# A change to a kernel

A Trainium2 kernel in Tile. Each change is traced through the code before it is run; then its result is given, and at the end why.

## The inputs

From the reference program:

~~~python
kernel_name = 'mk_gnn_ffn_d2_gnn_r8_2027c5'
~~~

The reference program's inputs, by name, type and shape:

~~~text
x: float32 [1250, 512]
src: int32 [41250]
dst: int32 [41250]
L0_gnn_wc: float32 [512, 512]
L0_gnn_wn: float32 [512, 512]
L0_gnn_bias: float32 [512]
L0_ffn_ln_g: float32 [512]
L0_ffn_ln_b: float32 [512]
L0_ffn_Wq: float32 [512, 512]
L0_ffn_Wk: float32 [512, 512]
L0_ffn_Wv: float32 [512, 512]
L0_ffn_Wo: float32 [512, 512]
L0_ffn_qn_g: float32 [64]
L0_ffn_kn_g: float32 [64]
L0_ffn_gate_W: float32 [512, 8]
L0_ffn_gate_b: float32 [8]
L0_ffn_W1: float32 [8, 512, 256]
L0_ffn_b1: float32 [8, 256]
L0_ffn_W2: float32 [8, 256, 512]
L0_ffn_b2: float32 [8, 512]
L1_gnn_W_self: float32 [512, 512]
L1_gnn_W_neigh: float32 [512, 512]
L1_gnn_bias: float32 [512]
L1_gnn_gamma: float32 [512]
L1_gnn_beta: float32 [512]
L1_ffn_pos_w: float32 [512, 1, 3]
L1_ffn_pos_b: float32 [512]
L1_ffn_qkv_w: float32 [1536, 512]
L1_ffn_qkv_b: float32 [1536]
L1_ffn_wo_w: float32 [512, 512]
L1_ffn_wo_b: float32 [512]
~~~

## The kernel

This version passes the check below. Parts that the changes do not touch are left out, as marked.

~~~python
from contextlib import ExitStack
import concourse.bass as bass
import concourse.tile as tile
from concourse import bass_isa, mybir
from concourse._compat import with_exitstack
from concourse.bass import ds
from concourse.masks import make_identity
F32 = mybir.dt.float32
F16 = mybir.dt.float16
BF16 = mybir.dt.bfloat16
F32R = mybir.dt.float32r
U16 = mybir.dt.uint16
# ... lines 13 to 16 left out
N = 1250
P = 125
T = N // P
D = 512
K = D // 128
H = 8
# ... lines 23 to 26 left out
NCK = NE // P
GC = 10
G = NCK // GC
# ... lines 30 to 33 left out
BANK = 50
# ... lines 35 to 40 left out
def tile_general(ctx: ExitStack, tc: tile.TileContext, a: dict, out: bass.AP):
# ... lines 42 to 44 left out
    keep = ctx.enter_context(tc.tile_pool(name="keep", bufs=1))
    wpool = ctx.enter_context(tc.tile_pool(name="wpool", bufs=3))
    work = ctx.enter_context(tc.tile_pool(name="work", bufs=2))
    def span(t0, t1):
        return slice(t0 * P, t1 * P)
    def load_w(w, name):
        t = wpool.tile([128, K, D], F32, tag="w", name=name)
        nc.sync.dma_start(t, w.rearrange("(k p) f -> p k f", p=128))
        return t
# ... lines 54 to 62 left out
        nc.scalar.dma_start(t, bass.AP(tensor=v.tensor, offset=v.offset, ap=[[0, P], [1, n]]))
# ... lines 64 to 68 left out
    X = keep.tile([P, T, D], F32, name="X")
# ... lines 70 to 73 left out
    with (
        tc.tile_pool(name="edges", bufs=1) as ix,
        tc.tile_pool(name="onehot", bufs=4) as oh,
        tc.tile_pool(name="ps_adj", bufs=2, space=PSUM) as ps_adj,
    ):
# ... lines 79 to 89 left out
        w_q = load_w(a["Wq"], "w_q")
# ... lines 91 to 99 left out
        bias1 = row(a["bias1"], "bias1")
# ... lines 101 to 104 left out
        qk_b = cols(a["qk_b"], "qk_b")
        v_b = row(a["v_b"], "v_b")
        wo_b = row(a["wo_b"], "wo_b")
# ... lines 108 to 137 left out
        below = ix.tile([G, T], F32, name="below")
        nc.vector.tensor_scalar(live, low, d_max, None, op0=ALU.is_le)
        nc.vector.tensor_scalar(below, low, float(P), d_min, op0=ALU.add, op1=ALU.is_gt)
# ... lines 141 to 155 left out
        for m in range(T):
            begin = nc.values_load(limits[0:1, 0, m : m + 1], min_val=0, max_val=NCK - GC)
            end = nc.values_load(limits[0:1, 1, m : m + 1], min_val=0, max_val=NCK)
# ... lines 159 to 180 left out
    def ps_mm():
        return psum.tile([128, 512], F32, tag="mm", name="ps_mm")
    def ps_tp():
        return psum.tile([128, 512], F32, tag="tp", name="ps_tp", bufs=2)
    def ps_o():
        return psum.tile([128, 512], F32, tag="o", name="ps_o", bufs=2)
    def ps_sm():
        return psum.tile([128, 512], F32, tag="sm", name="ps_sm", bufs=1)
    def norm(dest, x):
        st = work.tile([P, 6], F32, name="st")
        mv = work.tile([P, 2], F32, name="mv")
        rs = work.tile([P, 1], F32, name="rs")
# ... lines 193 to 198 left out
    def transposed(x):
        ps = ps_tp()
        for k in range(K):
            nc.tensor.transpose(ps[:, k * P : (k + 1) * P], x[:, k * 128 : (k + 1) * 128], ident[:P, :P])
        return ps[:, : K * P].rearrange("p (k n) -> p k n", k=K)
    def product(ps, xT, t, w):
        for k in range(K):
            nc.tensor.matmul(ps, xT[:, k, span(t, t + 1)], w[:, k, :], start=(k == 0), stop=(k == K - 1))
    with tc.tile_pool(name="g0", bufs=1) as g0:
        hT = g0.tile([128, K, N], F32, name="hT")
# ... lines 209 to 217 left out
        for t in range(T):
# ... lines 219 to 223 left out
            own = ps_mm()
            product(own[:P], hT, t, w_c)
            agg = ps_o()
# ... lines 227 to 238 left out
        oT = work.tile([128, K, P], F32, tag="xT4", name="oT")
# ... lines 240 to 243 left out
        for t0 in range(0, n_tiles, 4):
# ... lines 245 to 261 left out
    w_k = load_w(a["Wk"], "w_k")
    w_v = load_w(a["Wv"], "w_v")
# ... lines 264 to 266 left out
    with tc.tile_pool(name="qkv0", bufs=1) as qkv0:
        qT = qkv0.tile([128, K, N], F32, name="qT")
        kT = qkv0.tile([128, K, N], F32, name="kT")
        V = qkv0.tile([P, T, D], F32, name="V")
        for t in range(T):
# ... lines 272 to 275 left out
            hT = work.tile([128, K, P], F32, tag="xT4", name="hT_t")
            ps = transposed(h2)
            for k in range(K):
                nc.scalar.activation(hT[:, k, :], ps[:, k, :], AF.Identity,
                                     bias=ln_b[:, k : k + 1], scale=ln_g[:, k : k + 1])
# ... lines 281 to 300 left out
        with tc.tile_pool(name="att0", bufs=2) as at0:
            row_state = {}
            def scores0(i, h):
# ... lines 304 to 321 left out
                nm = at0.tile([P, 1], F32, name="nm")
# ... lines 323 to 336 left out
    with tc.tile_pool(name="moe", bufs=2) as moe:
        gate = moe.tile([P, T, E], F32, name="gate", bufs=1)
        for t in range(T):
# ... lines 340 to 345 left out
            nm = moe.tile([P, 1], F32, name="nm")
# ... lines 347 to 358 left out
        for e in range(E):
            if e + 2 < E:
                experts[e + 2] = load_expert(e + 2)
            elif e + 2 == E:
                w_s = load_w(a["W_self"], "w_s")
            else:
                w_m = load_w(a["W_neigh"], "w_m")
            w1, w2 = experts.pop(e)
            hid = moe.tile([128, FF // 128, N], F32, name="hid")
            for f in range(FF // 128):
                for t0, t1 in CHUNKS:
# ... lines 370 to 375 left out
                    nc.scalar.activation(hid[:, f, span(t0, t1)], ps[:, :n], AF.Gelu_apprx_tanh,
                                         bias=b1[:, c : c + 1])
# ... lines 378 to 385 left out
    with tc.tile_pool(name="g1", bufs=1) as g1, tc.tile_pool(name="adj", bufs=2) as adj:
        w_q = load_w(a["qkv"][:, :D], "w_q1")
        hT = g1.tile([128, K, N], F32, name="hT1")
# ... lines 389 to 396 left out
        for t in range(T):
            at = adj.tile([P, N], F32, name="at")
            nc.gpsimd.tensor_copy(at, ATu[:, t, :])
            deg = work.tile([P, 1], F32, name="rc")
# ... lines 401 to 409 left out
            own = ps_mm()
            product(own[:P], hT, t, w_s)
            agg = ps_o()
# ... lines 413 to 422 left out
    w_k = load_w(a["qkv"][:, D : 2 * D], "w_k1")
    w_v = load_w(a["qkv"][:, 2 * D :], "w_v1")
    with tc.tile_pool(name="qkv1", bufs=1) as qkv1:
        qT = qkv1.tile([128, K, N], F32, name="qT1")
        kT = qkv1.tile([128, K, N], F32, name="kT1")
        V = qkv1.tile([P, T, D], F32, name="V1")
        with tc.tile_pool(name="conv", bufs=1) as conv:
            hT = conv.tile([128, K, N + 2], F32, name="hTp")
            xT = conv.tile([128, K, N], F32, name="xT")
# ... lines 432 to 461 left out
        with tc.tile_pool(name="att1", bufs=2) as at1:
            row_state = {}
            def scores1(i, h):
                if h == 0:
                    sums = work.tile([P, H], F32, name="sums")
                    row_state[i] = (ps_o(), sums)
                sums = row_state[i][1]
                j, b = h // 2, h % 2 * DH
                s = at1.tile([P, N], F32, name="s1")
                for t0, t1 in CHUNKS:
                    ps = ps_mm()
                    nc.tensor.matmul(ps[:P, : (t1 - t0) * P], qT[b : b + DH, j, span(i, i + 1)],
                                     kT[b : b + DH, j, span(t0, t1)], start=True, stop=True)
                    nc.scalar.copy(s[:, span(t0, t1)], ps[:P, : (t1 - t0) * P])
                best = at1.tile([P, TOPK], F32, name="best")
                rest = at1.tile([P, N], F32, name="rest")
                nc.vector.max(out=best[:, 0:8], in_=s)
                nc.vector.match_replace(out=rest, in_to_replace=best[:, 0:8], in_values=s, imm_value=LOWEST)
                nc.vector.max(out=best[:, 8:16], in_=rest)
                nc.vector.match_replace(out=rest, in_to_replace=best[:, 8:16], in_values=rest, imm_value=LOWEST)
                nm = at1.tile([P, 1], F32, name="nm1")
                nc.vector.tensor_scalar(nm, best[:, 0:1], -1.0, None, op0=ALU.mult)
                nc.scalar.activation(s, s, AF.Exp, bias=nm)
                nc.vector.scalar_tensor_tensor(s, rest, LOWEST, s, op0=ALU.is_equal, op1=ALU.mult,
                                               accum_out=sums[:, h : h + 1])
                return s
            def values1(i, h, probs):
                weighted_values(row_state[i][0], h, probs, V, T, at1)
            def finish1(i):
                oT = attention_out(*row_state.pop(i), i)
                ps = ps_sm()
                for k in range(K):
                    nc.tensor.matmul(ps[:P], oT[:, k, :], w_o[:, k, :], start=(k == 0), stop=(k == K - 1))
                nc.vector.tensor_add(X[:, i, :], X[:, i, :], ps[:P])
                nc.sync.dma_start(out[span(i, i + 1), :], X[:, i, :])
# ... lines 497 to 504 left out
def tile_usual(ctx: ExitStack, tc: tile.TileContext, a: dict, out: bass.AP):
    nc = tc.nc
    PSUM = bass.MemoryType.PSUM
    def pool(name, bufs, side="right"):
        p = tc.tile_pool(name=name, bufs=bufs, side=side, reuse_waits="tile")
        return p, p.__enter__()
    def close(*pools):
        for p in pools:
            p.__exit__(None, None, None)
# ... lines 514 to 516 left out
    wpool_pool, wpool = pool("wpool", 3)
    EVEN, ODD = slice(0, DH), slice(DH, 128)
    PAIRS = ((EVEN, ODD), (ODD, EVEN))
    def span(t0, t1):
        return slice(t0 * P, t1 * P)
    def load_w(w, name):
        t = wpool.tile([128, K, D], F32, tag="w", name=name)
        nc.sync.dma_start(t, w.rearrange("(k p) f -> p k f", p=128))
        return t
# ... lines 526 to 534 left out
        nc.sync.dma_start(t, bass.AP(tensor=v.tensor, offset=v.offset, ap=[[0, P], [1, n]]))
# ... lines 536 to 540 left out
    X = keep.tile([P, T, D], F32, name="X")
    atu_pool, atu = pool("atu", 1, "left")
    CT = atu.tile([P, T, N], F16, name="CT")
    deg = keep.tile([P, T], F32, name="deg")
    edges = keep.tile([P, 1], F32, name="edges")
    def stats(pool, x):
        st = pool.tile([P, 6], F32, name="st")
        mv = pool.tile([P, 2], F32, name="mv")
        rs = pool.tile([P, 1], F32, name="rs")
        nc.vector.bn_stats(st, x)
        nc.vector.bn_aggr(mv, st)
        nc.vector.tensor_scalar(rs, mv[:, 1:2], EPS, None, op0=ALU.add)
        nc.vector.reciprocal(rs, rs)
        nc.scalar.sqrt(rs, rs)
        return mv, rs
# ... lines 556 to 584 left out
    qk_b = cols(a["qk_b"], "qk_b")
    w_q = load_w(a["Wq"], "w_q")
# ... lines 587 to 629 left out
    with (
        tc.tile_pool(name="ps_adj", bufs=4, space=PSUM) as ps_adj,
        tc.tile_pool(name="ps_g0", bufs=3, space=PSUM) as ps_g0,
    ):
# ... lines 634 to 663 left out
        def node_stats(t):
            mv, rs = stats(g0t, X[:, t, :])
            hs[t] = (mv, rs)
        def node_norm(t):
            mv, rs = hs[t]
            hs[t] = g0t.tile([P, D], F32, name="h0", bufs=2)
# ... lines 670 to 690 left out
        late, banks, touched, hs, hTs = [], {}, {}, {}, {}
# ... lines 692 to 695 left out
        final = {b: max(c for c in touched if b in touched[c]) for b in range(N // BANK)}
# ... lines 697 to 700 left out
        for r in range(rounds):
# ... lines 702 to 708 left out
            while order and (order[0][0] <= r or r == rounds - 1):
                _, i, t = order.pop(0)
# ... lines 711 to 715 left out
    def ps_mm():
        return psum.tile([128, 512], F32, tag="mm", name="ps_mm")
    def ps_tp(dtype=F32):
        return psum.tile([128, 512 * 4 // mybir.dt.size(dtype)], dtype, tag="tp", name="ps_tp", bufs=2)
    def ps_o():
        return psum.tile([128, 512], F32, tag="o", name="ps_o", bufs=2)
    def ps_sm():
        return psum.tile([128, 512], F32, tag="sm", name="ps_sm", bufs=1)
    def transposed(x):
        ps = ps_tp()
        for k in range(K):
            nc.tensor.transpose(ps[:, k * P : (k + 1) * P], x[:, k * 128 : (k + 1) * 128], ident[:P, :P])
        return ps[:, : K * P].rearrange("p (k n) -> p k n", k=K)
    def product(ps, xT, t, w):
        for k in range(K):
            nc.tensor.matmul(ps, xT[:, k, span(t, t + 1)], w[:, k, :], start=(k == 0), stop=(k == K - 1))
    def summed(ps, ad):
        for n, (t, part) in enumerate((t, part) for t in range(T) for part in (nb_hi, nb_lo)):
            nc.tensor.matmul(ps, ad[:, t, :], part[:, t, :], start=(n == 0), stop=(n == 2 * T - 1))
    w_k = load_w(a["Wk"], "w_k")
    w_v = load_w(a["Wv"], "w_v")
    y_pool, y0 = pool("y0", 1)
    qT = yT = y0.tile([128, K, N], F32, name="yT")
    stacks_pool, stacks_p = pool("stacks", 3)
    work_pool, work = pool("work", 2)
    adj_pool, adj = pool("adj", 2)
    nc.vector.memset(deg, 0.0)
    ads, cnts, hs, hTs = {}, {}, {}, {}
    def adj_turn(t):
        if t >= T:
            return
        ads[t] = adj.tile([P, T, P], F32R, name="ad")
        for h in range(2):
# ... lines 749 to 751 left out
            nc.scalar.copy(ads[t][:, 5 * h : 5 * h + 5, :],
# ... lines 753 to 755 left out
        nc.scalar.activation(junk, CT[:, t, :], AF.Identity, accum_out=cnts[t])
    def adj_sum(t):
        nc.gpsimd.tensor_add(X[:, t, :], X[:, t, :], bias0)
        rc = cnts.pop(t)
# ... lines 760 to 762 left out
        ad = ads.pop(t)
        nc.vector.tensor_reduce(part, ad.bitcast(F32), AX.X, ALU.add)
        nc.vector.tensor_add(deg, deg, part)
        agg = ps_o()
        summed(agg[:P], ad)
        nc.vector.scalar_tensor_tensor(X[:, t, :], agg[:P], rc, X[:, t, :], op0=ALU.mult, op1=ALU.add)
    def norms0(t):
        if t >= T:
            return
        h = work.tile([P, D], F32, name="h")
        norm(h, X[:, t, :])
        hs[t] = work.tile([P, D], F32, name="u")
        norm(hs[t], h)
    def turn0(t):
        if t >= T:
            return
        hT = work.tile([128, K, P], F32, tag="xT4", name="hT_t")
        ps = transposed(hs.pop(t))
        for k in range(K):
            nc.scalar.activation(hT[:, k, :], ps[:, k, :], AF.Identity,
                                 bias=ln_b[:, k : k + 1], scale=ln_g[:, k : k + 1])
        hTs[t] = hT
# ... lines 785 to 792 left out
    close(adj_pool, g0_pool)
    qkv0_pool, qkv0 = pool("qkv0", 1, "left")
    K2 = qkv0.tile([128, H, N], F32R, name="K2")
    V_all = qkv0.tile([128, T * D], F32, name="V")
    V = V_all[:P].rearrange("p (t d) -> p t d", t=T)
    kn_gs = const.tile([128, 1], F32, name="kn_gs")
    nc.vector.tensor_scalar(kn_gs, kn_g, float(DH) ** 0.5, None, op0=ALU.mult)
    def project0(t, w):
        ps = ps_mm()
        product(ps[:P], hTs[t], 0, w)
        sq = work.tile([P, D], F32, name="sq")
        nc.scalar.square(sq, ps[:P])
        ss = work.tile([P, H], F32, name="ss")
        nc.vector.tensor_reduce(ss, sq.rearrange("p (h d) -> p h d", h=H), AX.X, ALU.add)
        nc.vector.tensor_scalar(ss, ss, 1e-12, None, op0=ALU.add)
# ... lines 808 to 810 left out
    def scaled0(ps, ss):
        xn = work.tile([P, H, DH], F32, tag="heads", name="xn")
        nc.vector.tensor_mul(xn, ps[:P].rearrange("p (h d) -> p h d", h=H),
                             ss[:, :, None].to_broadcast([P, H, DH]))
        return xn
    def keep_q0(t, xn):
        nc.vector.tensor_scalar(qT[:, :, span(t, t + 1)], transposed(xn.rearrange("p h d -> p (h d)")),
                                qn_g, None, op0=ALU.mult)
    def keep_k0(t, xn):
        ps = transposed(xn.rearrange("p h d -> p (h d)"))
        for a_, (own, other) in enumerate(PAIRS):
            hi, lo = (K2[r, a_::2, span(t, t + 1)] for r in (own, other))
            nc.scalar.activation(hi, ps[own], AF.Copy, scale=kn_gs[own])
            nc.vector.scalar_tensor_tensor(lo, ps[own], kn_gs[own], hi.bitcast(F32),
                                           op0=ALU.mult, op1=ALU.subtract)
    steps = [(i, j) for i in (8, 9, 7, 6, 5, 4, 3, 2, 1, 0) for j in range(K)]
    stacks, score, es, pTs, outs, oTs, sums, rest = {}, {}, {}, {}, {}, {}, {}, []
    def on(n):
        return 0 <= n < len(steps)
    def halves0(n):
# ... lines 831 to 833 left out
        S = stacks[n] = stacks_p.tile([128, 2, 2, P], F32R, name="stacks")
        for a_, (own, other) in enumerate(PAIRS):
            hi, lo = S[own, 0, a_, :], S[own, 1, a_, :]
            q = qT[own, j, span(i, i + 1)]
            nc.scalar.copy(hi, q)
            nc.gpsimd.tensor_sub(lo, q, hi.bitcast(F32))
            nc.sync.dma_start(S[other, 1, a_, :].bitcast(F32), hi.bitcast(F32))
            nc.sync.dma_start(S[other, 0, a_, :].bitcast(F32), lo.bitcast(F32))
    for t in range(T):
        q = project0(t, w_q)
        k = project0(t, w_k)
        qn = scaled0(*q)
        ps = ps_mm()
        product(ps[:P], hTs[t], 0, w_v)
        nc.scalar.copy(V[:, t, :], ps[:P])
# ... lines 849 to 856 left out
        hTs.pop(t)
    nc.vector.tensor_reduce(edges, deg, AX.X, ALU.add)
    nc.vector.tensor_scalar(deg, deg, 1.0, None, op0=ALU.max)
    nc.vector.reciprocal(deg, deg)
    close(work_pool)
# ... lines 862 to 874 left out
    with (
        tc.tile_pool(name="att0", bufs=2, side="right", reuse_waits="tile") as at0,
        tc.tile_pool(name="ps_s0", bufs=1, space=PSUM, reuse_waits="tile") as ps_s0,
        tc.tile_pool(name="ps_t0", bufs=1, space=PSUM, reuse_waits="tile") as ps_t0,
        tc.tile_pool(name="ps_o0", bufs=1, space=PSUM, reuse_waits="tile") as ps_o0,
    ):
        def scores0(n, a_):
# ... lines 882 to 884 left out
            end = (i + 1) * P
            if n < SMALL:
                ps = score[n, a_] = ps_s0.tile([128, 3 * 512], F32, tag=f"S{a_}", name="S")[:P]
            else:
                if a_ == 0:
                    shared[0] = ps_s0.tile([128, 3 * 512], F32, tag=f"S{n % 2}", name="S")
                ps = score[n, a_] = shared[0][:P, a_ * 512 : a_ * 512 + 512]
            for n0 in range(0, end, 512):
                n1 = min(n0 + 512, end)
                for x in range(2):
                    w = n0 + (n1 - n0 + 1) // 2 * 2
                    nc.tensor.matmul(ps[:, n0:w], stacks[n][:, x, a_, :], K2[:, 2 * j + a_, n0:w],
# ... lines 897 to 901 left out
        def largest0(n, a_):
            if not on(n):
                return
            s = score[n, a_][:, : (steps[n][0] + 1) * P]
            nm = at0.tile([P, 1], F32, tag=f"nm{a_}", name="nm")
            nc.vector.tensor_reduce(nm, s, AX.X, ALU.max, negate=True)
            score[n, a_] = (s, nm)
        def weights0(n, a_):
# ... lines 910 to 913 left out
            s, nm = score.pop((n, a_))
            e = es[n, a_] = at0.tile([P, N], F32, tag=f"e{a_}", name="e")
            nc.scalar.activation(e[:, : (steps[n][0] + 1) * P], s, AF.Exp, bias=nm, accum_out=sums[n][:, a_ : a_ + 1])
# ... lines 917 to 923 left out
        def turns0(n):
# ... lines 925 to 928 left out
            def turn(m, a_, t0, t1):
# ... lines 930 to 935 left out
                else:
                    nc.scalar.copy(dest, got)
            blocks = [(a_, t0) for a_ in range(2) for t0 in range(0, i + 1, 4)]
            return [lambda m=m, a_=a_, t0=t0: turn(m, a_, t0, min(t0 + 4, i + 1)) for m, (a_, t0) in enumerate(blocks)]
        def values0(n, part):
# ... lines 941 to 943 left out
            if part == 0:
                outs[n] = ps_o0.tile([128, 512], F32, tag="o", name="O")
                nc.tensor.transpose(outs[n][:, 256 : 256 + P], sums.pop(n), ident[:P, :P])
            for t in range((i + 1) * part // 3, (i + 1) * (part + 1) // 3):
                for a_ in range(2):
                    h = 2 * j + a_
                    nc.tensor.matmul(outs[n][a_ * DH : (a_ + 1) * DH, :P], V[:, t, h * DH : (h + 1) * DH],
# ... lines 951 to 963 left out
        def scale0(n):
# ... lines 965 to 970 left out
            nc.scalar.copy(R, outs[n][:, 256 : 256 + P])
            nc.vector.tensor_mul(oTs[i][:, j, :], outs.pop(n)[:, :P], R)
            if j == K - 1:
                rest.extend((i, f) for f in range(K))
        def project0(ps=None):
            if not rest and not gated:
                return
            if ps is None:
                ps = ps_o0.tile([128, 512], F32, tag="o", name="O")
            i = f = g = None
            if rest:
                i, f = rest.pop(0)
# ... lines 983 to 985 left out
            if gated:
                g = gated.pop(0)
# ... lines 988 to 991 left out
        def finish0():
            while quarter:
                i, f, g, ps = quarter.pop(0)
                if f is not None:
# ... lines 996 to 998 left out
                if g is not None:
                    nc.vector.tensor_add(gate[:, g, :], ps[:P, 128 : 128 + E], gate_b)
        nc.scalar.copy(b2_h, b2)
# ... lines 1002 to 1006 left out
        w_o = load_w(a["Wo"], "w_o")
        for a_ in range(2):
            scores0(0, a_)
        for n in range(len(steps) + 2):
# ... lines 1011 to 1013 left out
            def turn(last=False):
                for f in turns if last else turns[:1]:
                    f()
                del turns[: len(turns) if last else 1]
                for f in fills if last else fills[:1]:
                    f()
                del fills[: len(fills) if last else 1]
# ... lines 1021 to 1040 left out
            turn(last=True)
# ... lines 1042 to 1046 left out
        while rest or gated:
            S = ps_s0.tile([128, 3 * 512], F32, tag="S0", name="S")
# ... lines 1049 to 1053 left out
    with tc.tile_pool(name="moe", bufs=2, side="right") as moe:
        top = moe.tile([P, T], F32, name="top", bufs=1)
        nc.vector.tensor_reduce(top, gate, AX.X, ALU.max)
        nc.vector.tensor_sub(gate, gate, top[:, :, None].to_broadcast([P, T, E]))
        nc.scalar.activation(gate, gate, AF.Exp)
        nc.vector.tensor_reduce(top, gate, AX.X, ALU.add)
        nc.vector.reciprocal(top, top)
        nc.vector.tensor_mul(gate, gate, top[:, :, None].to_broadcast([P, T, E]))
# ... lines 1062 to 1077 left out
        def hidden(e, hid, w1, f, t0, t1):
            n = (t1 - t0) * P
            ps = ps_mm()
# ... lines 1081 to 1084 left out
            nc.scalar.activation(hid[:, f, span(t0, t1)], ps[:, :n], AF.Gelu_apprx_tanh, bias=b1[:, c : c + 1])
        def outputs(e, hid, w2, t):
            ps = ps_o()
# ... lines 1088 to 1090 left out
            nc.vector.scalar_tensor_tensor(X[:, t, :], ps[:P], gate[:, t, e : e + 1], X[:, t, :],
                                           op0=ALU.mult, op1=ALU.add)
        for e in range(E):
            if e + 2 < E:
                experts[e + 2] = load_expert(e + 2)
            elif e + 2 == E:
                w_s = load_w(a["W_self"], "w_s")
            else:
                w_m = load_w(a["W_neigh"], "w_m")
            w1, w2 = experts.pop(e)
            hid = moe.tile([128, FF // 128, N], F32, name="hid")
            late = CHUNKS[1:] + CHUNKS[:1] if e == 0 else CHUNKS
            for f in range(FF // 128):
                for t0, t1 in late:
                    if e == 0 and t0 > 0:
                        nc.scalar.activation(hid[:, f, span(t0, t1)], part(f, t0, t1),
                                             AF.Gelu_apprx_tanh, bias=b1[:, f : f + 1])
                        continue
# ... lines 1109 to 1116 left out
            if e == 0:
                manual.__exit__(None, None, None)
                close(qkv0_pool)
    close(gate_pool, stacks_pool, y_pool)
    rows1_pool, rows1 = pool("rows1", 1)
    bias1 = row(a["bias1"], "bias1", pool=rows1)
    gamma = row(a["gamma"], "gamma", pool=rows1)
    beta1 = row(a["beta"], "beta1", pool=rows1)
    v_b = row(a["v_b"], "v_b", pool=rows1)
    wo_b = row(a["wo_b"], "wo_b", pool=rows1)
    slots_pool, slots = pool("slots", 1)
    xc_pool, xc = pool("xc", 1)
    work_pool, work = pool("work1", 2)
    g1_pool, g1 = pool("g1", 1, "left")
    adj_pool, adj = pool("adj1", 2, "left")
    nb_hi = g1.tile([P, T, D], F32R, name="nb_hi1")
# ... lines 1133 to 1168 stand in the diff
        u, mv, rs = us.pop(t)
        nm = work.tile([P, 1], F32, name="nm1_")
        nc.vector.scalar_tensor_tensor(nm, mv[:, 0:1], -1.0, rs, op0=ALU.mult, op1=ALU.mult)
        nc.scalar.activation(u, u, AF.Identity, bias=nm, scale=rs)
        nc.gpsimd.tensor_mul(u, u, gamma)
        nc.gpsimd.tensor_add(X[:, t, :], X[:, t, :], u)
    def stats1(t):
        if 0 <= t < T:
            hs[t] = stats(work, X[:, t, :])
    def normed1(t):
        if 0 <= t < T:
            h = work.tile([P, D], F32, name="h")
            normed(h, X[:, t, :], *hs[t])
            hs[t] = h
# ... lines 1183 to 1199 stand in the diff
            nc.vector.scalar_tensor_tensor(c, at[:, :, :P], pos_w[:, k, 0:1], c, op0=ALU.mult, op1=ALU.add)
# ... lines 1201 to 1252 stand in the diff
    psum_pool.__exit__(None, None, None)
    TINY = 2.0 ** -22
    wo_pool, wo_p = pool("wo", 1)
    w_o = wo_p.tile([128, K, D], F32, name="w_o1")
    nc.sync.dma_start(w_o, a["wo"].rearrange("(k p) f -> p k f", p=128))
    GROUPS = ((0, 4), (4, 8), (8, 12), (12, 16), (16, 20))
    bad = const.tile([1, 1], I32, name="bad")
    with (
        tc.tile_pool(name="att1", bufs=2, side="right", reuse_waits="tile") as at1,
        tc.tile_pool(name="ps_s1", bufs=1, space=PSUM) as ps_s1,
        tc.tile_pool(name="ps_t1", bufs=1, space=PSUM) as ps_t1,
        tc.tile_pool(name="ps_o1", bufs=1, space=PSUM) as ps_o1,
    ):
        signs = at1.tile([P, T * H], F32, name="signs", bufs=1)
        steps = [(i, j) for i in range(T) for j in range(K)]
        last = len(steps) - 1
        score, found, bests, es, pTs, outs, turned = {}, {}, {}, {}, {}, {}, {}
        def halves1(i, a_):
            if i >= T:
                return
            if a_ == 0:
                stacks[i] = at1.tile([128, 2, H, P], F32R, name="stacks")
            S = stacks[i]
            own, other = PAIRS[a_]
            hi, lo = S[own, 0, a_::2, :], S[own, 1, a_::2, :]
            q = qT[own, :, span(i, i + 1)]
            nc.scalar.copy(hi, q)
            nc.gpsimd.tensor_sub(lo, q, hi.bitcast(F32))
            nc.sync.dma_start(S[other, 1, a_::2, :].bitcast(F32), hi.bitcast(F32))
            nc.sync.dma_start(S[other, 0, a_::2, :].bitcast(F32), lo.bitcast(F32))
        def scores1(n, a_, *chunks):
            if n > last:
                return
            i, j = steps[n]
            h = 2 * j + a_
            if (n, a_) not in score:
                score[n, a_] = ps_s1.tile([P, 3 * 512], F32, tag=f"S{a_}", name="S")
            for c in chunks:
                n0, n1 = c * 512, min(c * 512 + 512, N)
                for x in range(2):
                    nc.tensor.matmul(score[n, a_][:, n0:n1], stacks[i][:, x, h, :], K2[:, h, n0:n1],
                                     start=(x == 0), stop=(x == 1))
        def first1(n, a_):
            if n > last:
                return
            i, j = steps[n]
            h = 2 * j + a_
            if h == 0:
# ... lines 1301 to 1312 stand in the diff
            nm, gap, top = found[n, a_]
            rest = at1.tile([P, N], F32, name="rest", bufs=1)
            nc.vector.match_replace(out=rest, in_to_replace=top[:, 0:8], in_values=score[n, a_][:, :N],
                                    imm_value=LOWEST)
            found[n, a_] = (nm, gap, top, rest)
        def second1(n, a_):
            if n > last:
                return
            nm, gap, top, rest = found[n, a_]
# ... lines 1322 to 1328 stand in the diff
            e = at1.tile([P, N], F32, tag=f"e{a_}", name="e")
            nc.scalar.activation(e, score[n, a_][:, :N], AF.Exp, bias=found[n, a_][0])
            es[n, a_] = e
        def select1(n, a_):
# ... lines 1333 to 1339 stand in the diff
        def turn1(n, g):
            if not 0 <= n <= last:
                return
            if g == 0:
                pTs[n] = at1.tile([P, 2 * T, P], F32, name="pT1")
            turned[n, g] = ps_t1.tile([128, 512], F32, tag="t", name="ps_t1")
            g0, g1 = GROUPS[g]
            for b in range(g0, g1):
                nc.tensor.transpose(turned[n, g][:P, span(b - g0, b - g0 + 1)],
                                    es[n, b // T][:, span(b % T, b % T + 1)], ident[:P, :P])
        def keep1(n, g):
            if not 0 <= n <= last:
                return
            g0, g1 = GROUPS[g]
            nc.scalar.activation(pTs[n][:, g0:g1, :],
                                 turned.pop((n, g))[:P, : (g1 - g0) * P].rearrange("p (t n) -> p t n", n=P),
                                 AF.Relu)
        def sums1(i):
            d = sums[i] = at1.tile([P, H, TOPK], F32, name="d_best", bufs=1)
            best = bests.pop(i)
            nc.gpsimd.tensor_sub(d, best, best[:, :, 0:1].to_broadcast([P, H, TOPK]))
        def sums_exp1(i):
            nc.scalar.activation(sums[i], sums[i], AF.Exp)
        def sums_over1(i):
            r = at1.tile([P, H], F32, name="r1", bufs=1)
            nc.vector.tensor_reduce(r, sums[i], AX.X, ALU.add)
            nc.vector.reciprocal(r, r)
            sums[i] = r
        def sums_wide1(i):
            r = sums[i]
            rb = at1.tile([P, H, DH], F32, name="rb1", bufs=1)
            nc.gpsimd.tensor_copy(rb, r[:, :, None].to_broadcast([P, H, DH]))
            sums[i] = rb.rearrange("p h d -> p (h d)")
        def sums_turn1(i):
            turned[i] = ps_t1.tile([128, 512], F32, tag="t", name="ps_t1")
            rb = sums.pop(i)
            for k in range(K):
                nc.tensor.transpose(turned[i][:, span(k, k + 1)], rb[:, k * 128 : (k + 1) * 128], ident[:P, :P])
        def sums_keep1(i):
            R = sums[i] = at1.tile([128, K, P], F32, name="R1", bufs=1)
            nc.scalar.copy(R, turned.pop(i)[:, : K * P].rearrange("p (k n) -> p k n", k=K))
        def scale1(i):
            nc.gpsimd.tensor_mul(oTs[i], oTs[i], sums.pop(i))
        def values1(n, t0, t1):
            if not 0 <= n <= last:
                return
            i, j = steps[n]
            if t0 == 0:
                outs[n] = ps_o1.tile([128, 512], F32, tag="o", name="O")
            pT = pTs[n]
            for t in range(t0, t1):
                for a_ in range(2):
                    h = 2 * j + a_
                    nc.tensor.matmul(outs[n][a_ * DH : (a_ + 1) * DH, :P],
                                     V[:, t, h * DH : (h + 1) * DH], pT[:, a_ * T + t, :],
                                     start=(t == 0), stop=(t == T - 1))
        def outputs1(n):
            if not 0 <= n <= last:
                return
            i, j = steps[n]
            if j == 0:
                oTs[i] = at1.tile([128, K, P], F32, name="oT1", bufs=3)
            nc.scalar.copy(oTs[i][:, j, :], outs.pop(n)[:, :P])
# ... lines 1403 to 1406 left out
                nc.tensor.matmul(y, oTs[i][:, k, :], w_o[:, k, cols], start=(k == 0), stop=(k == K - 1))
            projected.append((i, cols, y))
        def finish1():
            while projected:
                i, cols, y = projected.pop(0)
                if cols.start == 0:
                    ys[i] = at1.tile([P, D], F32, name="y1")
                nc.vector.tensor_add(ys[i][:, cols], X[:, i, cols], y)
                if cols.stop == D:
                    nc.sync.dma_start(out[span(i, i + 1), :], ys.pop(i))
        stacks, sums, oTs, ys, projected = {}, {}, {}, {}, []
        with tc.manual_schedule():
            for a_ in range(2):
                halves1(0, a_)
            scores1(0, 0, 2, 0, 1)
            for n in range(len(steps) + 3):
# ... lines 1423 to 1479 stand in the diff
        nc.vector.tensor_reduce(worst[:, 0:1], signs, AX.X, ALU.add)
        nc.vector.tensor_copy(worst[:, 1:2], edges)
        nc.gpsimd.partition_all_reduce(worst, worst, P, bass_isa.ReduceOp.add)
        missing = at1.tile([1, 1], F32, name="missing", bufs=1)
        nc.vector.tensor_scalar(missing, worst[0:1, 1:2], -1.0, float(NE), op0=ALU.mult, op1=ALU.add)
        nc.vector.tensor_tensor(missing, missing, worst[0:1, 0:1], ALU.max)
        nc.vector.tensor_scalar(bad, missing, 0.5, None, op0=ALU.is_gt)
    anew = nc.values_load(bad[0:1, 0:1], min_val=0, max_val=1)
    close(wo_pool, qkv1_pool, keep_pool, const_pool)
    return anew
def kernel(**inputs):
    import numpy as np
    import concourse.bacc as bacc
    from concourse.bass_utils import run_bass_kernel_spmd
    v = {k: np.asarray(x) for k, x in inputs.items()}
# ... lines 1495 to 1497 left out
    arrays = {
# ... lines 1499 to 1521 left out
        "bias1": v["L1_gnn_bias"],
# ... lines 1523 to 1526 left out
        "qkv": v["L1_ffn_qkv_w"].T,
        "qk_b": columns(v["L1_ffn_qkv_b"][: 2 * D]),
        "v_b": v["L1_ffn_qkv_b"][2 * D :],
        "wo": v["L1_ffn_wo_w"].T,
        "wo_b": v["L1_ffn_wo_b"],
# ... lines 1532 to 1543 left out
~~~

## The check

Each version is built for the chip and then run in the instruction-level simulator with its race detector on. The run must end, and the outputs must be finite and agree with the reference within bounds. A version can fail by a data race, a semaphore race, a deadlock, NaN or inf, wrong values, a read of memory that it has not written, or a refusal by the build. The simulator fills memory that was never written with NaN and refuses most reads of bytes that still belong to an earlier tile. Tile gives a tile its slot at its first write; tiles of one tag take their slots in the order in which the code first writes them, while other ready work may be reordered; a deadlock over slots is found when the kernel is built.

## Change 1, to the kernel above

~~~diff
--- before.py
+++ after.py
@@ -1133,36 +1133,39 @@
     nb_lo = g1.tile([P, T, D], F32R, name="nb_lo1")
     slot = slots.tile([128, T, D], F32, name="slot")
     hT = slot[:, :, : K * (P + 2)].rearrange("p t (k n) -> p t k n", k=K)
+    inT = slot[:, :, : K * P].rearrange("p t (k n) -> p t k n", k=K)
     w_q = load_w(a["qkv"][:, :D], "w_q1")
     for t in range(T):
         h = work.tile([P, D], F32, name="h")
         norm(h, X[:, t, :])
         nc.gpsimd.tensor_add(X[:, t, :], X[:, t, :], beta1)
-        xT = work.tile([128, K, P], F32, tag="xT4", name="hT1")
-        nc.scalar.copy(xT, transposed(h))
+        nc.scalar.copy(inT[:, t, :, :], transposed(h))
         ps = ps_mm()
-        product(ps[:P], xT, 0, w_m)
+        product(ps[:P], inT[:, t, :, :], 0, w_m)
         split(nb_hi[:, t, :], nb_lo[:, t, :], ps[:P])
-        ps = ps_mm()
-        product(ps[:P], xT, 0, w_s)
-        nc.vector.tensor_add(slot[:P, t, :], ps[:P], bias1)
-    w_k = load_w(a["qkv"][:, D : 2 * D], "w_k1")
-    w_v = load_w(a["qkv"][:, 2 * D :], "w_v1")
+    w_k, w_v = (wpool.tile([128, K, D], F32, tag="w", name=name) for name in ("w_k1", "w_v1"))
+    for w, c in ((w_v, 2), (w_k, 1)):
+        nc.sync.dma_start(w, a["qkv"][:, c * D : (c + 1) * D].rearrange("(k p) f -> p k f", p=128))
     manual = tc.manual_schedule()
     manual.__enter__()
     xT = xc.tile([128, K, N], F32, name="xT")
-    us, hs = {}, {}
+    us, hs, aggs = {}, {}, {}
     def cast1(t):
         if t < T:
             ads[t] = adj.tile([P, T, P], F32R, name="ad1")
             nc.scalar.copy(ads[t], CT[:, :, span(t, t + 1)])
+    def own1(t):
+        ps = ps_mm()
+        product(ps[:P], inT[:, t, :, :], 0, w_s)
+        us[t] = work.tile([P, D], F32, name="u")
+        nc.vector.tensor_add(us[t], ps[:P], bias1)
     def adj_sum1(t):
-        agg = ps_o()
-        summed(agg[:P], ads.pop(t))
-        u = work.tile([P, D], F32, name="u")
-        nc.vector.scalar_tensor_tensor(u, agg[:P], deg[:, t : t + 1], slot[:P, t, :], op0=ALU.mult, op1=ALU.add)
-        mv, rs = stats(work, u)
-        us[t] = (u, mv, rs)
+        aggs[t] = ps_o()
+        summed(aggs[t][:P], ads.pop(t))
+    def joined1(t):
+        u = us[t]
+        nc.vector.scalar_tensor_tensor(u, aggs.pop(t)[:P], deg[:, t : t + 1], u, op0=ALU.mult, op1=ALU.add)
+        us[t] = (u, *stats(work, u))
     def scale1_(t):
         if not 0 <= t < T:
             return
@@ -1183,17 +1186,16 @@
     def turn1_(t):
         if not 0 <= t < T:
             return
-        nc.gpsimd.tensor_add(X[:, t, :], X[:, t, :], wo_b)
         nc.scalar.copy(hT[:, t, :, 1 : P + 1], transposed(hs.pop(t)))
         if t == 0:
             nc.vector.memset(hT[:, t, :, 0:1], 0.0)
         else:
-            nc.vector.tensor_copy(hT[:, t, :, 0:1], hT[:, t - 1, :, P : P + 1])
-            nc.vector.tensor_copy(hT[:, t - 1, :, P + 1 : P + 2], hT[:, t, :, 1:2])
+            nc.scalar.copy(hT[:, t, :, 0:1], hT[:, t - 1, :, P : P + 1])
+            nc.scalar.copy(hT[:, t - 1, :, P + 1 : P + 2], hT[:, t, :, 1:2])
         if t == T - 1:
             nc.vector.memset(hT[:, t, :, P + 1 : P + 2], 0.0)
-    def conv1(t0, t1):
-        for k in range(K):
+    def conv1(t0, t1, *ks):
+        for k in ks:
             c = xT[:, k, span(t0, t1)].rearrange("p (t n) -> p t n", n=P)
             at = hT[:, t0:t1, k, :]
             nc.scalar.activation(c, at[:, :, 1 : P + 1], AF.Identity, bias=pos_b[:, k : k + 1], scale=pos_m[:, k : k + 1])
@@ -1201,52 +1203,70 @@
             nc.vector.scalar_tensor_tensor(c, at[:, :, 2:], pos_w[:, k, 2:3], c, op0=ALU.mult, op1=ALU.add)
     pos_m = const.tile([128, K], F32, name="pos_m")
     nc.vector.tensor_scalar(pos_m, pos_w[:, :, 1], 1.0, None, op0=ALU.add)
-    cast1(0)
-    for t in range(T + 3):
-        cast1(t + 1)
-        if t < T:
-            adj_sum1(t)
-        stats1(t - 2)
-        scale1_(t)
-        normed1(t - 2)
-        turn1_(t - 3)
-        if t - 3 == 2:
-            conv1(0, 2)
-    close(work_pool, adj_pool, g1_pool, atu_pool)
-    qkv1_pool, qkv1 = pool("qkv1", 1, "left")
-    qT = qkv1.tile([128, K, N], F32, name="qT1")
-    K2 = qkv1.tile([128, H, N], F32R, name="K2")
-    V = qkv1.tile([P, T, D], F32, name="V1")
-    def project1_(t0, t1):
+    def project1_(t0, t1, w, *fs):
         n = (t1 - t0) * P
-        for w in (w_q, w_k):
-            for f in range(K):
-                ps = ps_mm()
-                for k in range(K):
-                    nc.tensor.matmul(ps[:, :n], w[:, k, f * 128 : (f + 1) * 128], xT[:, k, span(t0, t1)],
-                                     start=(k == 0), stop=(k == K - 1))
-                if w is w_q:
-                    nc.vector.tensor_scalar(qT[:, f, span(t0, t1)], ps[:, :n], qk_b[:, f : f + 1],
-                                            float(D) ** -0.5, op0=ALU.add, op1=ALU.mult)
-                    continue
-                for i, (own, other) in enumerate(PAIRS):
-                    hi, lo = (K2[r, 2 * f + i, span(t0, t1)] for r in (own, other))
-                    b = qk_b[own, K + f : K + f + 1]
-                    nc.scalar.activation(hi, ps[own, :n], AF.Identity, bias=b)
-                    nc.vector.scalar_tensor_tensor(lo, ps[own, :n], b, hi.bitcast(F32),
-                                                   op0=ALU.add, op1=ALU.subtract)
+        for f in fs:
+            ps = ps_mm()
+            for k in range(K):
+                nc.tensor.matmul(ps[:, :n], w[:, k, f * 128 : (f + 1) * 128], xT[:, k, span(t0, t1)],
+                                 start=(k == 0), stop=(k == K - 1))
+            if w is w_q:
+                nc.vector.tensor_scalar(qT[:, f, span(t0, t1)], ps[:, :n], qk_b[:, f : f + 1],
+                                        float(D) ** -0.5, op0=ALU.add, op1=ALU.mult)
+                continue
+            for i, (own, other) in enumerate(PAIRS):
+                hi, lo = (K2[r, 2 * f + i, span(t0, t1)] for r in (own, other))
+                b = qk_b[own, K + f : K + f + 1]
+                nc.scalar.activation(hi, ps[own, :n], AF.Identity, bias=b)
+                nc.vector.scalar_tensor_tensor(lo, ps[own, :n], b, hi.bitcast(F32),
+                                               op0=ALU.add, op1=ALU.subtract)
     def values1_(t0, t1):
         for t in range(t0, t1):
             ps = ps_mm()
             product(ps[:P], xT, t, w_v)
             nc.vector.tensor_add(V[:, t, :], ps[:P], v_b)
-    conv1(2, 6)
-    project1_(0, 2)
+    cast1(0)
+    for t in range(T):
+        cast1(t + 1)
+        own1(t)
+        turn1_(t - 2)
+        adj_sum1(t)
+        if 4 <= t < 8:
+            conv1(0, 2, t - 4)
+        elif t >= 8:
+            conv1(2, 6, *((0, 1) if t == 8 else (2,)))
+        stats1(t - 1)
+        normed1(t - 1)
+        joined1(t)
+        scale1_(t)
+    close(adj_pool, g1_pool, atu_pool)
+    qkv1_pool, qkv1 = pool("qkv1", 1, "left")
+    qT = qkv1.tile([128, K, N], F32, name="qT1")
+    K2 = qkv1.tile([128, H, N], F32R, name="K2")
+    V = qkv1.tile([P, T, D], F32, name="V1")
+    turn1_(T - 2)
+    project1_(0, 2, w_q, 0, 1)
+    conv1(2, 6, 3)
+    project1_(0, 2, w_q, 2, 3)
+    stats1(T - 1)
+    normed1(T - 1)
+    project1_(0, 2, w_k, 0)
+    turn1_(T - 1)
+    close(work_pool)
+    project1_(0, 2, w_k, 1, 2, 3)
     values1_(0, 2)
-    conv1(6, 10)
-    project1_(2, 6)
+    for f in range(K):
+        project1_(2, 6, w_q, f)
+        conv1(6, 10, f)
+    for f in range(K):
+        project1_(2, 6, w_k, f)
     values1_(2, 6)
-    project1_(6, 10)
+    for w in (w_q, w_k):
+        for f in range(K):
+            project1_(6, 10, w, f)
+            nc.gpsimd.tensor_add(X[:, f + 4 * (w is w_k), :], X[:, f + 4 * (w is w_k), :], wo_b)
+    for t in range(8, T):
+        nc.gpsimd.tensor_add(X[:, t, :], X[:, t, :], wo_b)
     values1_(6, 10)
     manual.__exit__(None, None, None)
     close(xc_pool, slots_pool, rows1_pool, wpool_pool, rows_pool)
@@ -1301,12 +1321,17 @@
                 bests[i] = at1.tile([P, H, TOPK], F32, name="best")
             top = bests[i][:, h, :]
             nm = at1.tile([P, 1], F32, tag=f"nm{a_}", name="nm1")
-            gap = at1.tile([P, 1], F32, tag=f"gap{a_}", name="gap")
             nc.vector.max(out=top[:, 0:8], in_=score[n, a_][:, :N])
             nc.gpsimd.tensor_scalar(nm, top[:, 0:1], -1.0, None, op0=ALU.mult)
+            found[n, a_] = (nm, None, top)
+        def gap1(n, a_):
+            if n > last:
+                return
+            nm, _, top = found[n, a_][:3]
+            gap = at1.tile([P, 1], F32, tag=f"gap{a_}", name="gap")
             nc.gpsimd.tensor_scalar(gap, top[:, 7:8], -1.0, top[:, 0:1], op0=ALU.mult, op1=ALU.max)
             nc.gpsimd.tensor_scalar(gap, gap, TINY, None, op0=ALU.mult)
-            found[n, a_] = (nm, gap, top)
+            found[n, a_] = (nm, gap, *found[n, a_][2:])
         def without1(n, a_):
             if n > last:
                 return
@@ -1322,7 +1347,7 @@
             below = at1.tile([P, 1], F32, tag=f"below{a_}", name="below")
             nc.vector.max(out=top[:, 8:16], in_=rest)
             nc.gpsimd.tensor_scalar(below, top[:, 15:16], -1.0, gap, op0=ALU.mult, op1=ALU.add)
-            found[n, a_] = below
+            found[n, a_] = (nm, below)
         def weights1(n, a_):
             if n > last:
                 return
@@ -1333,7 +1358,7 @@
             if not 0 <= n <= last:
                 return
             sg = at1.tile([P, N], F16, tag=f"sg{a_}", name="sg", bufs=1)
-            nc.scalar.activation(sg, score.pop((n, a_))[:, :N], AF.Sign, bias=found.pop((n, a_)),
+            nc.scalar.activation(sg, score.pop((n, a_))[:, :N], AF.Sign, bias=found.pop((n, a_))[1],
                                  accum_out=signs[:, 2 * n + a_ : 2 * n + a_ + 1])
             e = es[n, a_]
             nc.gpsimd.tensor_mul(e, e, sg)
@@ -1423,57 +1448,63 @@
                 i, c = n // K - 1, n % K
                 i = i if i < T else None
                 final = i == T - 1
-                if i is not None and i >= 0 and c == 1 and not final:
-                    sums_over1(i)
+                end = i is not None and i >= 0
+                values1(n - 2, 0, 5)
+                values1(n - 2, 5, 8)
+                if end and c == 0:
+                    sums1(i)
                 first1(n, 0)
-                values1(n - 2, 0, 5)
+                without1(n, 0)
+                turn1(n - 1, 0)
+                values1(n - 2, 8, T)
+                gap1(n, 0)
                 select1(n - 1, 1)
-                turn1(n - 1, 0)
-                values1(n - 2, 5, 8)
+                second1(n, 0)
                 keep1(n - 1, 0)
-                without1(n, 0)
-                scores1(n, 1, 2, 1, 0)
+                scores1(n, 1, 1)
                 if n <= last and c < 2:
                     halves1(steps[n][0] + 1, c)
-                weights1(n, 0)
+                outputs1(n - 2)
+                if end and c == 0:
+                    sums_exp1(i)
+                    if final:
+                        sums_over1(i)
+                        sums_wide1(i)
                 turn1(n - 1, 1)
-                values1(n - 2, 8, T)
                 keep1(n - 1, 1)
-                second1(n, 0)
-                outputs1(n - 2)
-                if i is not None and i >= 0:
-                    if c == 0:
-                        sums1(i)
-                    if c == 1 and not final:
-                        sums_wide1(i)
-                    if c == (1 if final else 2):
+                if end and c == (1 if final else 3):
+                    if final:
                         sums_turn1(i)
                         sums_keep1(i)
-                    if c == (1 if final else 3):
-                        scale1(i)
+                    scale1(i)
+                scores1(n, 1, 2)
+                weights1(n, 0)
+                scores1(n, 1, 0)
+                if end and c == 2 and not final:
+                    sums_turn1(i)
+                    sums_keep1(i)
                 first1(n, 1)
-                select1(n, 0)
-                turn1(n - 1, 2)
+                gap1(n, 1)
                 if final:
                     project1(*((i - 1, c, D // 2) if c < 2 else (i, 0, D)))
                 elif i is not None and i >= 1:
                     project1(i - 1, c)
-                scores1(n + 1, 0, 2)
+                finish1()
+                without1(n, 1)
+                turn1(n - 1, 2)
+                select1(n, 0)
+                if end and c == 1 and not final:
+                    sums_over1(i)
                 keep1(n - 1, 2)
-                if i is not None and i >= 0 and c == 0:
-                    sums_exp1(i)
-                    if final:
-                        sums_over1(i)
-                        sums_wide1(i)
-                without1(n, 1)
                 turn1(n - 1, 3)
+                second1(n, 1)
+                scores1(n + 1, 0, 0, 2, 1)
+                weights1(n, 1)
                 keep1(n - 1, 3)
-                scores1(n + 1, 0, 0, 1)
-                weights1(n, 1)
                 turn1(n - 1, 4)
+                if end and c == 1 and not final:
+                    sums_wide1(i)
                 keep1(n - 1, 4)
-                second1(n, 1)
-                finish1()
         nc.vector.tensor_scalar(signs, signs, float(N - 2 * TOPK), None, op0=ALU.add)
         nc.vector.tensor_mul(signs, signs, signs)
         worst = at1.tile([P, 2], F32, name="worst", bufs=1)
~~~

### Trace

1. The hunks in order.
   - First loop: new view `inT` over `slot`. The tag `xT4` leaves `work1`, and the `w_s` product leaves the loop. `w_k`/`w_v` become explicit `wpool` tiles (tag "w", 3 slots), loaded in the order `w_v`, `w_k`.
   - `own1`, `adj_sum1`, `joined1`: tags `u`, "mm", "o".
   - `turn1_`: the `wo_b` add leaves, and two edge copies move to ScalarE. `conv1` takes a list of k.
   - The loop and tail are reordered, `project1_` is cut up, `close(work_pool)` is later, and the `wo_b` adds are placed in the tail.
   - `first1` is split into `first1`/`gap1`. `found` becomes `(nm, below)` after `second1`.
   - The main attention loop is reordered: tags S0, S1, "t", "o", `rest`, `gap`, `best`.

2. `inT` against `hT`. Row t of `slot` has 512 floats. `inT` takes 4*125 = 500 and `hT` takes 4*127 = 508. `nc.scalar.copy(inT[:, t, :, :], transposed(h))` fills all 128 partitions (transposing [125,128] blocks gives [128,125]).
   Can `turn1_` overwrite row t before `own1(t)` reads it? Trip t=2: `own1(2)` reads row 2, then `turn1_(0)` writes row 0, last read by `own1(0)`. Trip t=9: `turn1_(7)` writes row 7 and an edge of row 6. Rows 8 and 9 are written after the loop, past `own1(9)`. Every overwrite is later in code than the read, and both views belong to the one tile `slot`, so Tile orders them.

3. Convolution edges. `conv1(0, 2, t - 4)` at t=4 needs the right edge of row 1, written by `turn1_(2)`, which ran earlier in that trip. `conv1(2, 6, ...)` at t=8 needs the edge of row 5, from `turn1_(6)`, also earlier in that trip. k runs 0,1 at t=8, 2 at t=9, and 3 in the tail: all four. `conv1(6, 10, f)` follows `turn1_(T - 1)`, which memsets the last edge. The left edge of row 0 is memset. All read columns are written.

4. `hs` and `us`. At trip t, `normed1(t - 1)` reads X row t-1, finished by `scale1_(t-1)` one trip earlier. `turn1_(t - 2)` pops the `h` of the previous trip, so at most two `h` are live in 2 buffers. After the loop: `turn1_(8)`, then stats and norm of 9, then `turn1_(9)`. `us[t] = (u, *stats(work, u))` gives the three values that `u, mv, rs = us.pop(t)` takes. `u` lives inside one trip. `aggs[t]` takes one "o" slot and `joined1` frees it in the trip.

5. Weight slots. In tag "w", `w_s`, `w_m` and `w_q` fill three slots. `w_v` is written first and takes the slot of `w_m`, free after the first loop. `w_k` then needs a further slot, and `w_s` is now read until `own1(9)` inside the manual block, later in code than the `w_k` DMA.
   Is that a deadlock? The DMA sits on SP. The printed manual block issues no SP DMA, and nothing before `own1(9)` reads `w_k` or `w_v`. Their first readers are `project1_(0, 2, w_k, 0)` and `values1_(0, 2)`, both after the loop. So the wait has no cycle through data or slots: `own1(9)` depends on `inT`, `w_s`, `bias1`, a "mm" slot and `u`. A cycle would arise only if entering `manual_schedule` required all earlier instructions to be placed first. The printed lines do not show this. It stays the main risk.

6. Space while `work1` overlaps `qkv1`. Left side before: CT 25000 + nb 40960 + ad 10000 = 75960 bytes. `qkv1`: 20000 + 40000 + 20480 = 80480, so 4520 more, against 2*2000 = 4000 gone from `work1`. Net growth over the old peak is about 520 bytes. The known parts (wpool 24576, X 20480, five `rows1` rows 10240, `slot` 20480, `xT` 20000, left 80480, `work1` about 8500) come to about 185 KB, against the roughly 208 KiB usable per partition that the Trainium skill's SBUF page gives. The small constants are left out of print, so this is not a full total, but there is slack of over 25 KB.

7. `wo_b`. X rows 0..3 are added under `w_q`, 4..7 under `w_k`, 8 and 9 in the last loop: each once. All stats of X are earlier, and `project1`'s read is later. The rows pool closes after. GpSimd on SBUF operands is legal.

8. `found`. Head 0: `first1` gives `(nm, None, top)`, `without1` gives `(nm, None, top, rest)`, `gap1` gives `(nm, gap, top, rest)`, and `second1` unpacks four. Head 1: `gap1` comes before `without1`, giving a 3-tuple and then a 4-tuple. Does `weights1` still find `nm` after `second1`? It takes `found[n, a_][0]`, now `nm` of `(nm, below)`, and `select1` takes `[1]`. Both heads run `second1` before `weights1` before `select1`.

9. Score slots (one each). `select1(n-1, 1)` precedes `scores1(n, 1, 1)`, and `select1(n, 0)` precedes `scores1(n + 1, 0, ...)`. Chunks 1, 2, 0 all precede `first1(n, 1)`. `rest` has one buffer: `second1(n,0)` precedes `without1(n,1)`, and `second1(n,1)` precedes the next trip.

10. "t" (one slot). The order is turn 0/keep 0, turn 1/keep 1, optional sums turn/keep, turn 2/keep 2, 3, 4: strictly alternating. `project1`'s PSUM line is left out. In the passing order it stood between `turn1(n-1, 2)` and `keep1(n-1, 2)`. Now it stands where both "t" (after keep 1) and "o" (after `outputs1`) are free, and `finish1()` follows at once. Either tag works.
    `turn1(n-1, 0)` now precedes `select1(n-1, 1)`, but blocks 0..3 are all of head 0, selected in the previous trip. Block 10 comes in group 2, after the select.

11. Sums. A middle i: c=0 `sums1`, exp; c=1 over, wide; c=2 turn, keep; c=3 scale. `outputs1(4i+3)` runs at c=1. The last: n=40 does sums through wide; n=41 does `outputs1(39)`, turn, keep, scale; n=42 projects row 9. `bests.pop(i)` at c=0 follows `second1(n-1, 1)`. Complete.

12. Weighing. Values, slots and guards close in every place traced. The riskiest new access is the `w_k` load into the slot of `w_s`. It is ordered by that tile's release after `own1(9)`, with its first reader `project1_(0, 2, w_k, 0)` later still. A build deadlock there is possible but unshown. The forecast is a pass.

Verdict before the run: it passes the check (chance of passing: 74 in 100).

### Result

The version passed the check. It also gave the right result on a Trainium2 chip.

## Why change 1 passed

A near version was refused by the build:

~~~text
AssertionError: activation bias partition size mismatch: AP[0] has 1 partitions, AP[1] has 125 partitions
  line 1572, in kernel: tile_gnn_ffn_d2(tc, args, out)
  line 501, in tile_gnn_ffn_d2: anew = tile_usual(tc, a, out)
  line 1481, in tile_usual: weights1(n, 0)
  line 1355, in weights1: nc.scalar.activation(e, score[n, a_][:, :N], AF.Exp, bias=found[n, a_][0])
~~~

From that version to this one:

~~~diff
--- before.py
+++ after.py
@@ -1348,5 +1348,5 @@
             nc.vector.max(out=top[:, 8:16], in_=rest)
             nc.gpsimd.tensor_scalar(below, top[:, 15:16], -1.0, gap, op0=ALU.mult, op1=ALU.add)
-            found[n, a_] = below
+            found[n, a_] = (nm, below)
         def weights1(n, a_):
             if n > last:
@@ -1359,5 +1359,5 @@
                 return
             sg = at1.tile([P, N], F16, tag=f"sg{a_}", name="sg", bufs=1)
-            nc.scalar.activation(sg, score.pop((n, a_))[:, :N], AF.Sign, bias=found.pop((n, a_)),
+            nc.scalar.activation(sg, score.pop((n, a_))[:, :N], AF.Sign, bias=found.pop((n, a_))[1],
                                  accum_out=signs[:, 2 * n + a_ : 2 * n + a_ + 1])
             e = es[n, a_]
~~~

The change moves `second1` ahead of `weights1` for both heads. In the kernel before it, `weights1(n, 0)` stood before `second1(n, 0)` and `weights1(n, 1)` before `second1(n, 1)`. The line `found[n, a_] = below` was therefore harmless there: `found[n, a_][0]` still met a tuple beginning with `nm`.

In the new order `weights1` reads what `second1` left. This version keeps both values with `found[n, a_] = (nm, below)`, so `bias=found[n, a_][0]` is the [125, 1] tile `nm`. `select1` takes `below` by `found.pop((n, a_))[1]`.

The near version had the new order but still stored the bare tile `below`. There `[0]` indexes the tile and gives its first partition. That is the message exactly: "activation bias partition size mismatch: AP[0] has 1 partitions, AP[1] has 125 partitions", raised in `weights1(n, 0)`. The rule, that a bias must cover as many partitions as the other operand, comes from the message.

The two differing lines are the whole repair. The `[1]` in `select1` is needed because the entry is now a pair; what `select1` would do with the pair unindexed is not run.

The trace in hindsight. Step 8 decided it: it asked whether `weights1` "still find[s] `nm` after `second1`" and closed that with `(nm, below)`, the place where the near version was refused. One step has a wrong name: step 7 gives `project1` the later read of X, but the printed read, `X[:, i, cols]`, stands in `finish1`; that read is also later than the `wo_b` adds, so the conclusion holds. Step 5 left open how `manual_schedule` treats earlier instructions, a guess about the builder; the build shows that the `w_k` load into tag "w" makes no deadlock. Step 6 lacked the small constants; the build shows that the space suffices. Step 10 lacked the PSUM line of `project1`; the check found nothing wrong there. Step 12 named the `w_k` slot, not the changed shape of `found`, as the riskiest access.

To carry over. When a reorder moves a reader of a Python dict entry past the function that rewrites it, check the shape of the entry at the new place: indexing a bare tile with `[0]` silently takes one partition where a tuple member was meant.
